# Extending the two-instruction 512-column product form to more output tiles of the MLP layers, with its drain through ScalarE and VectorE

A Trainium2 kernel in raw Bass, reviewed for correctness before it was run.

## The reference

~~~python
import numpy as np
import jax
import jax.numpy as jnp
def _softmax(x, axis=-1):
    return jax.nn.softmax(x, axis=axis)
def _gelu(x):
    return jax.nn.gelu(x, approximate=True)
def _silu(x):
    return jax.nn.silu(x)
def _sigmoid(x):
    return jax.nn.sigmoid(x)
def _layernorm(x, axis=-1, eps=1e-05):
    m = jnp.mean(x, axis=axis, keepdims=True)
    v = jnp.var(x, axis=axis, keepdims=True)
    return (x - m) / jnp.sqrt(v + eps)
def _scatter_add(tgt, idx, src, axis=0):
    return tgt.at[idx].add(src)
def _segment_sum(src, seg, n):
    return jax.ops.segment_sum(src, seg, n)
kernel_name = 'mk_rec_standalone_d1_rec_r8_69cc1f'
def setup_inputs(seed: int=0):
    np.random.seed(seed)
    _w = jnp.asarray
    def _rec_inputs():
        import jax
        import jax.numpy as jnp
        _rk = jax.random.key(seed)
        r_bottom_output = -0.000185639 + 0.999941 * jax.random.normal(jax.random.fold_in(_rk, 1), (2048, 27, 128), jnp.float32)
        r_bottom_mlp_output = -1.39393e-06 + 0.999914 * jax.random.normal(jax.random.fold_in(_rk, 2), (2048, 128), jnp.float32)
        return (r_bottom_output, r_bottom_mlp_output)
    r_bottom_output, r_bottom_mlp_output = _rec_inputs()
    def _L0_rec_setup():
        import jax, jax.numpy as jnp
        import numpy as np
        B, F, D = (4096, 27, 128)
        NUM_PAIRS = F * (F - 1) // 2
        NUM_INTER = D + NUM_PAIRS + 1
        MLP_SIZES = [1024, 1024, 512, 256]
        OUT_DIM = 1
        _TRIL_I, _TRIL_J = np.tril_indices(F, -1)
        def _interact(bottom_output, bottom_mlp_output):
            dots = jnp.einsum('bfd,bgd->bfg', bottom_output, bottom_output)
            pairs = dots[:, _TRIL_I, _TRIL_J]
            pad = jnp.zeros((bottom_mlp_output.shape[0], 1), bottom_mlp_output.dtype)
            return jnp.concatenate([bottom_mlp_output, pairs, pad], axis=1)
        key = jax.random.key(seed)
        ks = jax.random.split(key, 16)
        inp = {'bottom_output': jax.random.normal(ks[0], (B, F, D), jnp.float32), 'bottom_mlp_output': jax.random.normal(ks[1], (B, D), jnp.float32)}
        dims = [NUM_INTER] + MLP_SIZES
        k = 2
        for li in range(len(MLP_SIZES)):
            fan_in, fan_out = (dims[li], dims[li + 1])
            w = jax.random.normal(ks[k], (fan_out, fan_in), jnp.float32) / np.sqrt(fan_in)
            if li == 0:
                w = w.at[:, -1].set(0.0)
            inp[f'w{li}'] = w
            inp[f'b{li}'] = jnp.zeros((fan_out,), jnp.float32)
            k += 1
        inp['w_out'] = jax.random.normal(ks[k], (OUT_DIM, MLP_SIZES[-1]), jnp.float32) / np.sqrt(MLP_SIZES[-1])
        inp['b_out'] = jnp.zeros((OUT_DIM,), jnp.float32)
        return inp
    _L0_rec_all = _L0_rec_setup()
    _L0_rec_in = {k: v for k, v in _L0_rec_all.items() if k in ('w0', 'b0', 'w1', 'b1', 'w2', 'b2', 'w3', 'b3', 'w_out', 'b_out')}
    del _L0_rec_all
    return {'r_bottom_output': r_bottom_output, 'r_bottom_mlp_output': r_bottom_mlp_output, 'L0_rec_w0': _L0_rec_in['w0'], 'L0_rec_b0': _L0_rec_in['b0'], 'L0_rec_w1': _L0_rec_in['w1'], 'L0_rec_b1': _L0_rec_in['b1'], 'L0_rec_w2': _L0_rec_in['w2'], 'L0_rec_b2': _L0_rec_in['b2'], 'L0_rec_w3': _L0_rec_in['w3'], 'L0_rec_b3': _L0_rec_in['b3'], 'L0_rec_w_out': _L0_rec_in['w_out'], 'L0_rec_b_out': _L0_rec_in['b_out']}
def reference(r_bottom_output, r_bottom_mlp_output, L0_rec_w0, L0_rec_b0, L0_rec_w1, L0_rec_b1, L0_rec_w2, L0_rec_b2, L0_rec_w3, L0_rec_b3, L0_rec_w_out, L0_rec_b_out):
    import jax
    import jax.numpy as jnp
    def _L0_rec_ref(bottom_output, bottom_mlp_output, w0, b0, w1, b1, w2, b2, w3, b3, w_out, b_out):
        import jax, jax.numpy as jnp
        import numpy as np
        B, F, D = (4096, 27, 128)
        NUM_PAIRS = F * (F - 1) // 2
        NUM_INTER = D + NUM_PAIRS + 1
        MLP_SIZES = [1024, 1024, 512, 256]
        OUT_DIM = 1
        _TRIL_I, _TRIL_J = np.tril_indices(F, -1)
        def _interact(bottom_output, bottom_mlp_output):
            dots = jnp.einsum('bfd,bgd->bfg', bottom_output, bottom_output)
            pairs = dots[:, _TRIL_I, _TRIL_J]
            pad = jnp.zeros((bottom_mlp_output.shape[0], 1), bottom_mlp_output.dtype)
            return jnp.concatenate([bottom_mlp_output, pairs, pad], axis=1)
        x = _interact(bottom_output, bottom_mlp_output)
        for w, b in ((w0, b0), (w1, b1), (w2, b2), (w3, b3)):
            x = jax.nn.relu(x @ w.T + b)
        return x @ w_out.T + b_out
    y = _L0_rec_ref(r_bottom_output, r_bottom_mlp_output, L0_rec_w0, L0_rec_b0, L0_rec_w1, L0_rec_b1, L0_rec_w2, L0_rec_b2, L0_rec_w3, L0_rec_b3, L0_rec_w_out, L0_rec_b_out)
    return y
_drawn_inputs = setup_inputs
def setup_inputs(seed=0):
    import zlib
    import numpy as np
    out = dict(_drawn_inputs(seed))
    spreads = {'L0_rec_b0': (0.0, 0.8),
     'L0_rec_b1': (0.0, 0.8),
     'L0_rec_b2': (0.0, 0.761),
     'L0_rec_b3': (0.0, 0.678)}
    factors = {}
    for name, (base, spread) in spreads.items():
        noise = np.random.default_rng([zlib.crc32(name.encode()), seed]).standard_normal(out[name].shape)
        drawn = base * np.exp(spread * noise) if base else spread * noise
        out[name] = jnp.asarray(drawn.astype(out[name].dtype))
    for name, factor in factors.items():
        out[name] = (out[name] * factor).astype(out[name].dtype)
    return out
~~~

## The kernel before

This version passed the check below.

~~~python
from contextlib import ExitStack
import concourse.bass as bass
from concourse import mybir
F32 = mybir.dt.float32
F32R = mybir.dt.float32r
ALU = mybir.AluOpType
ACT = mybir.ActivationFunctionType
BATCH, FEATS, DIM = 2048, 27, 128
PAIRS = FEATS * (FEATS - 1) // 2
LAYERS = [(DIM + PAIRS + 1, 1024), (1024, 1024), (1024, 512), (512, 256)]
P = 128
CHUNK = 256
CHUNKS = BATCH // CHUNK
GROUP = 4
RUN = CHUNK // GROUP
GROUP_ROWS = GROUP * FEATS
QUAD = 32
UNIT_GROUPS = 4
UNIT_COLS = UNIT_GROUPS * GROUP_ROWS
UNITS = RUN // UNIT_GROUPS
ROWS_RING = 4
K_TILES = [-(-k // P) for k, _ in LAYERS]
M_TILES = [m // P for _, m in LAYERS]
TILE0 = [sum(K_TILES[j] * M_TILES[j] for j in range(n)) for n in range(5)]
W0_GROUPS = TILE0[1] // 4
W_GROUPS = TILE0[4] // 4 + 1
W0_ALL, SMALL, W1_ALL = list(range(W0_GROUPS)), [W0_GROUPS], list(range(9, 25))
W2_ALL, W3_ALL = list(range(25, 33)), list(range(33, 35))
ORDER = W0_ALL + SMALL + W1_ALL + W2_ALL + W3_ALL
BEFORE_CHUNK, LATE_WEIGHTS = ORDER.index(W1_ALL[0]), ORDER.index(W2_ALL[0])
HIGH, LOW, ALL = (0, 1), (2,), (0, 1, 2)
FIRST_SLOT = [sum(M_TILES[:n]) for n in range(4)]
SLOTS = sum(M_TILES)
LAST_LAYER = [(0, 0, 3, HIGH), (1, 0, 3, HIGH), (0, 3, 4, HIGH), (1, 3, 4, HIGH), (0, 0, 4, LOW), (1, 0, 4, LOW)]
ACC_RING, GRAM_RING, TURN_RING = 3, 4, 2
XT_RING, XT_LAG = 8, 2
assert ACC_RING + 1 + GRAM_RING == 8
RING_OF = [n % 3 for n in range(SLOTS - 1)] + [1]
HOOK, FIRST_HOOK, UNITS_A_HOOK, HOOKS_A_BURST = 36, 6, 2, 2
W1_EARLY, FIRST_UNIT, LATE_HOOK = 7, 6, 22
AHEAD, AHEAD_HOOK = 2, 48
AHEAD_UNITS = AHEAD * UNITS_A_HOOK
FULL_ROWS = 112
EARLY_SLOTS, SHORT_LAG = 8, 2
WIDE = [(0, m) for m in range(1, 6)] + [(1, m) for m in range(1, 6)] + [(2, 1)]
FULL_RING = 4
OUT_HOOK, EARLY_TILES = 1, 4
def groups_for(layer, m):
    first = ORDER.index([W0_ALL, W1_ALL, W2_ALL, W3_ALL][layer][0])
    return first + (m + 1) * K_TILES[layer] // 4
def slot_before(slot, first):
    def bank(of):
        return ACC_RING if first and of == ACC_RING else RING_OF[of % SLOTS]
    for of in range(slot - 1, -1 if first else slot - 1 - SLOTS, -1):
        if bank(of) == bank(slot):
            return of
    return None
def slot_of(layer, m):
    return FIRST_SLOT[layer] + m
PIECES = [(0, 9, 14, 0), (9, 4, 14, P), (13, 5, 13, P + 56), (18, 8, 13, 2 * P)]
PIECES_OF = [sum(q // P == t for _, _, _, q in PIECES) for t in range(3)]
BAND = [(q + i * nk, nk) for f, nf, nk, q in PIECES for i in range(nf)]
PAD_ROW, TILE_ROWS = 2 * P + 8 * 13, [9 * 14, 4 * 14 + 5 * 13, 8 * 13 + 1]
assert sum(nk for _, nk in BAND) == PAIRS and len(BAND) == FEATS - 1
def band_of_rows():
    out = []
    for a in range(1, FEATS):
        place = []
        for b in range(a):
            flat = min(x for x in (b * FEATS + a, a * FEATS + b) if 1 <= x % (FEATS + 1) <= BAND[x // (FEATS + 1)][1])
            place.append(BAND[flat // (FEATS + 1)][0] + flat % (FEATS + 1) - 1)
        b = 0
        while b < a:
            n = 1
            while b + n < a and place[b + n] - place[b + n - 1] == (place[b + 1] - place[b]) > 0:
                n += 1
            out.append((a * (a - 1) // 2 + b, n, place[b], place[b + 1] - place[b] if n > 1 else 1))
            b += n
    return out
ROW_RUNS = band_of_rows()
assert len({q + i * d for _, n, q, d in ROW_RUNS for i in range(n)}) == PAIRS
def unit_steps(n, ahead):
    steps = []
    for i in range(UNITS_A_HOOK):
        if n < UNITS // UNITS_A_HOOK:
            steps.append(("raw", ahead, n * UNITS_A_HOOK + i))
    if n and n % HOOKS_A_BURST == 0:
        for u in range((n - HOOKS_A_BURST) * UNITS_A_HOOK, n * UNITS_A_HOOK):
            steps.append(("gram", ahead, u))
    return steps
UNIT_HOOKS = UNITS // UNITS_A_HOOK + 1
def first_steps():
    steps = []
    for u in range(UNITS + XT_LAG):
        if u < UNITS:
            steps.append(("turn", u))
        if 1 <= u <= SHORT_LAG:
            steps.append(("early", u - 1))
        elif u >= XT_LAG + SHORT_LAG:
            steps.append(("early", u - XT_LAG))
    steps += [("spill",), ("mlp",)] + [("weights", n) for n in range(BEFORE_CHUNK)]
    return steps + [("gather",)]
def first_hooks():
    places = [FIRST_UNIT + 5 * i for i in range(UNIT_HOOKS)]
    hooks = [[] for _ in range(3 * sum(K_TILES[n] * M_TILES[n] for n in range(3)) // FIRST_HOOK)]
    for n in range(BEFORE_CHUNK + W1_EARLY, LATE_WEIGHTS):
        hooks[n - BEFORE_CHUNK - W1_EARLY].append(("weights", n))
    for u, place in enumerate(places):
        hooks[place] += unit_steps(u, 1)
    for n in range(LATE_WEIGHTS, W_GROUPS):
        hooks[LATE_HOOK + 3 * (n - LATE_WEIGHTS)].append(("weights", n))
    assert places[-1] < AHEAD_HOOK
    for n in range(AHEAD):
        hooks[AHEAD_HOOK + 6 * n] += unit_steps(n, 2)
    return hooks
def hooks_of(now, ahead):
    hooks = [unit_steps(n, 1) for n in range(AHEAD, UNIT_HOOKS)] if now else []
    if ahead:
        hooks += [[] for _ in range(len(hooks), 3 * TILE0[2] // HOOK)] + [unit_steps(n, 2) for n in range(AHEAD)]
    return hooks
def chunk_steps(now, ahead, first):
    steps, done = [], 0
    hooks = first_hooks() if first else hooks_of(now, ahead)
    every = FIRST_HOOK if first else HOOK
    hooks.reverse()
    def products(layer, m, k, k1, parts):
        nonlocal done
        while k < k1:
            n = k1 - k
            n = max(1, min(n, (every - done % every) // len(parts)))
            steps.append(("mm", layer, m, k, k + n, parts))
            k += n
            done += len(parts) * n
            passed = done % every < len(parts) * n
            if passed and hooks:
                steps.extend(hooks.pop())
            if passed and done // every == OUT_HOOK:
                steps.append(("out",))
    if first:
        steps += [("mm", 0, m, 0, 1, ALL) for m in range(EARLY_TILES)]
        steps += [("weights", BEFORE_CHUNK + n) for n in range(W1_EARLY)] + [("pairs", 0)]
    for layer in range(3):
        for m in range(M_TILES[layer]):
            if (layer, m) == (2, 2) and now:
                steps.append(("mlp",))
            k = 1 if first and layer == 0 and m < EARLY_TILES else 0
            for parts in (HIGH, LOW) if m == 0 else (ALL,):
                products(layer, m, k, K_TILES[layer], parts)
    assert not any(hooks)
    if now:
        steps.append(("pairs", 1))
    steps += [("mm", 3) + piece for piece in LAST_LAYER]
    return steps
def steps_of(c):
    fixed = isinstance(c, int)
    return chunk_steps(not (fixed and c == CHUNKS - 1), not (fixed and c >= CHUNKS - 2), fixed and c == 0)
def dlrm_program(nc, x, x_mlp, w0, b0, w1, b1, w2, b2, w3, b3, w_out, b_out, y):
    weights = [w0, w1, w2, w3]
    biases = [b0, b1, b2, b3]
    with ExitStack() as ctx:
        def sb(name, shape, dt=F32):
            return ctx.enter_context(nc.sbuf_tensor(name, shape, dt))
        def sem(name):
            return ctx.enter_context(nc.semaphore(name))
        def shared(*specs):
            with ExitStack() as inner:
                return [inner.enter_context(nc.sbuf_tensor(n, s, F32)) for n, s in specs]
        w_hi = sb("w_hi", [P, TILE0[4] * P], F32R)
        w_raw, = shared(("w_raw", [P, TILE0[4] * P]))
        w_lo = sb("w_lo", [P, TILE0[4] * P], F32R)
        x0 = sb("x0", [P, 4, 2, CHUNK], F32R)
        pairs = sb("pairs", [P, 3, CHUNK])
        h_full = sb("h_full", [P, FULL_RING, CHUNK])
        stage_pairs, = shared(("stage_pairs", [P, 8, PAIRS + 1]))
        _, weighted = shared(("weighted_gap", [P, 5 * 2 * CHUNK]), ("weighted", [P, CHUNK]))
        h_a = sb("h_a", [P, 8, 2, CHUNK], F32R)
        early_rows, = shared(("early_rows", [P, EARLY_SLOTS, UNIT_GROUPS, DIM]))
        h_b = sb("h_b", [P, 8, 2, CHUNK], F32R)
        rows = sb("rows", [P, ROWS_RING, UNIT_GROUPS, DIM])
        mlp_rows = sb("mlp_rows", [P, 2, P])
        xt = sb("xt", [P, XT_RING, UNIT_GROUPS, GROUP * QUAD])
        grams = sb("grams", [P, FEATS, RUN])
        ident = sb("ident", [P, P])
        stage_small, = shared(("stage_small", [24, P]))
        y_row = sb("y_row", [1, CHUNK])
        small_t = sb("small_t", [P, 24])
        ones = sb("ones", [P, 1], F32R)
        bout = sb("bout", [1, 1])
        acc = ctx.enter_context(nc.psum_tensor("acc", [P, ACC_RING, 512], F32))
        side_ps = ctx.enter_context(nc.psum_tensor("side_ps", [P, 512], F32))
        gram_ps = ctx.enter_context(nc.psum_tensor("gram_ps", [P, GRAM_RING, 512], F32))
        small_loaded = sem("small_loaded")
        w0_pairs_loaded = sem("w0_pairs_loaded")
        w0_in_order = sem("w0_in_order")
        w0_dense_loaded = sem("w0_dense_loaded")
        w1_loaded = [sem(f"w1_loaded{i}") for i in range(4)]
        w2_loaded = [sem(f"w2_loaded{i}") for i in range(2)]
        w3_loaded = sem("w3_loaded")
        early_loaded = [sem(f"early_loaded{i}") for i in range(UNITS)]
        rows_loaded = [sem(f"rows_loaded{i}") for i in range(ROWS_RING)]
        mlp_loaded = sem("mlp_loaded")
        ident_ready = sem("ident_ready")
        pairs_zeroed = sem("pairs_zeroed")
        xt_zeroed = sem("xt_zeroed")
        w_turned = sem("w_turned")
        w_hi_done = sem("w_hi_done")
        w_done = sem("w_done")
        turned = sem("turned")
        xt_done = sem("xt_done")
        gram_done = sem("gram_done")
        grams_done = sem("grams_done")
        spilled = sem("spilled")
        gathered = [sem(f"gathered{t}") for t in range(3)]
        pairs_hi_done = sem("pairs_hi_done")
        pairs_done = sem("pairs_done")
        filled = sem("filled")
        drained = sem("drained")
        low_moved = sem("low_moved")
        halves_added = sem("halves_added")
        high_done = sem("high_done")
        split_done = sem("split_done")
        mlp_turned = sem("mlp_turned")
        mlp_hi_done = sem("mlp_hi_done")
        mlp_done = sem("mlp_done")
        weighed = sem("weighed")
        summed_hi_done = sem("summed_hi_done")
        summed_done = sem("summed_done")
        out_filled = sem("out_filled")
        out_drained = sem("out_drained")
        y_stored = sem("y_stored")
        step_n, step_u, step_c = FEATS * DIM, UNIT_GROUPS * GROUP * FEATS * DIM, CHUNK * FEATS * DIM
        full_dims = [[DIM, FULL_ROWS], [GROUP * step_n, UNIT_GROUPS], [1, DIM]]
        x_full = bass.AP(x.tensor, 0, [[step_c, CHUNKS - 1], [step_u, UNITS]] + full_dims)
        block_dims = [[FEATS * DIM, UNIT_GROUPS * GROUP], [1, QUAD]]
        x_blocks = [bass.AP(x.tensor, QUAD * q, [[step_c, CHUNKS], [step_u, UNITS], [DIM, QUAD]] + block_dims)
                    for q in range(DIM // QUAD)]
        mlp_view = x_mlp.rearrange("(c t p) d -> c p t d", t=2, p=P)
        y_view = y.rearrange("(c n) o -> c o n", n=CHUNK)
        blocks = nc.dram_tensor("blocks", (QUAD, FEATS, CHUNK), F32).ap()
        def split_count(c, slot):
            return c * FIRST_SLOT[3] + slot + 1
        def wide_count(c, layer, m):
            return (c - 1) * len(WIDE) + WIDE.index((layer, m)) + 1
        def slot_count(c, slot):
            return c * SLOTS + slot + 1
        def acc_slot(c, slot):
            if isinstance(c, int) and c == 0 and slot == ACC_RING:
                return side_ps[:, :]
            return acc[:, RING_OF[slot], :]
        def is_wide(c, layer, m):
            return (layer, m) in WIDE and not (isinstance(c, int) and c == 0)
        def turned_bank(u):
            return side_ps if u % TURN_RING else acc[:, ACC_RING - 1]
        mlp_bank = side_ps[:, 0:CHUNK]
        out_bank = side_ps[0:1, CHUNK:]
        def in_tile(layer, k):
            src = x0 if layer == 0 else h_b if layer == 2 else h_a
            return src[:, k]
        def weight(part, layer, m, k):
            t = TILE0[layer] + m * K_TILES[layer] + k
            return part[:, t * P:(t + 1) * P]
        def weight_bank(n):
            return gram_ps[:, n % GRAM_RING, :] if n < LATE_WEIGHTS else side_ps[:, :]
        def raw_rows(n):
            k = 512 if n == 0 else LAYERS[n][0]
            return w_raw[:, TILE0[n] * P:TILE0[n + 1] * P].rearrange("p (m k) -> p m k", k=k)
        def samples(u):
            return xt[:, u % XT_RING].rearrange("p j (s f) -> p j s f", s=GROUP)[:, :, :, 0:FEATS]
        def gram_found(u):
            return gram_ps[:, u % GRAM_RING, 0:P].rearrange("p (j f) -> p j f", f=QUAD)[:, :, 0:FEATS]
        def gram_place(u):
            return grams[:, :, u * UNIT_GROUPS:(u + 1) * UNIT_GROUPS].rearrange("p g j -> p j g")
        def turned_cols(u):
            return turned_bank(u)[:, 0:UNIT_COLS].rearrange("p (j s f) -> p j s f", s=GROUP, f=FEATS)
        def spill_quad(engine, s):
            engine.dma_start(blocks[:, :, s * RUN:(s + 1) * RUN], grams[QUAD * s:QUAD * (s + 1)]).then_inc(spilled, 16)
        def gather_piece(engine, f, nf, nk, q):
            src = bass.AP(blocks.tensor, ((FEATS + 1) * f + 1) * CHUNK, [[(FEATS + 1) * CHUNK, nf], [CHUNK, nk], [1, CHUNK]])
            engine.dma_start(pairs[q % P:q % P + nf * nk, q // P], src).then_inc(gathered[q // P], 16)
        def early_rows_of(u):
            if u < EARLY_SLOTS:
                return early_rows[:, u]
            u -= EARLY_SLOTS
            return rows[:, u] if u < ROWS_RING else early_rows[:, u - ROWS_RING]
        def tile_of_group(g):
            return 4 * (g if g < W0_GROUPS else g - 1)
        def cols(ap):
            return ap.rearrange("p (s i) -> p s i", s=GROUP)
        def by_sample(ap):
            return ap.rearrange("p (i s) -> p s i", s=GROUP)
        block = ctx.enter_context(nc.Block())
        @block.sync
        def _(sp):
            def load_early(u):
                if u >= EARLY_SLOTS + ROWS_RING:
                    sp.wait_ge(turned, u - EARLY_SLOTS - ROWS_RING + 1)
                sp.dma_start(early_rows_of(u)[0:FULL_ROWS], x_full[0, u]).then_inc(early_loaded[u], 16)
            def load_rows(d, u):
                if isinstance(d, int) and d == 1 and u < ROWS_RING:
                    sp.wait_ge(turned, EARLY_SLOTS + u + 1)
                else:
                    sp.wait_ge(xt_done, d * UNITS + u + 1 - ROWS_RING)
                r = u % ROWS_RING
                for q in range(DIM // QUAD):
                    dst = rows[QUAD * q:QUAD * (q + 1), r].rearrange("p j (a i) -> p (j a) i", i=QUAD)
                    if isinstance(d, int) and d == CHUNKS - 1:
                        n = FEATS if u == UNITS - 1 else QUAD
                        src = bass.AP(x.tensor, d * step_c + u * step_u + QUAD * q, [[DIM, n]] + block_dims)
                        sp.dma_start(dst[0:n], src).then_inc(rows_loaded[r], 16)
                    else:
                        sp.dma_start(dst, x_blocks[q][d, u]).then_inc(rows_loaded[r], 16)
            def load_weights(layer, w, m0, m1, loaded):
                sp.dma_start(raw_rows(layer)[:, m0:m1, :],
                             w.rearrange("(m p) k -> p m k", p=P)[:, m0:m1, :]).then_inc(loaded, 16)
            def spill(d, quads=range(GROUP)):
                sp.wait_ge(grams_done, d * UNITS + UNITS)
                for s in quads:
                    spill_quad(sp, s)
            def gather(d, pieces=PIECES):
                sp.wait_ge(spilled, (d + 1) * GROUP * 16)
                if isinstance(d, int) and d == 0:
                    sp.wait_ge(pairs_zeroed, 1)
                for piece in pieces:
                    gather_piece(sp, *piece)
            def load_mlp(d):
                sp.dma_start(mlp_rows[:, :, :], mlp_view[d]).then_inc(mlp_loaded, 16)
            def store_y(c):
                sp.wait_ge(out_drained, c + 1)
                sp.dma_start(y_view[c], y_row[:, :]).then_inc(y_stored, 16)
            def chunk(c):
                sp.wait_ge(mlp_turned, c + 1)
                load_mlp(c + 1)
                start = isinstance(c, int) and c == 0
                for u in range(ROWS_RING if start else ROWS_RING + AHEAD_UNITS, UNITS):
                    load_rows(c + 1, u)
                    if u == UNITS - 4 and not start:
                        store_y(c - 1)
                more = not (isinstance(c, int) and c == CHUNKS - 2)
                if more:
                    for u in range(ROWS_RING):
                        load_rows(c + 2, u)
                spill(c + 1)
                gather(c + 1)
                if more:
                    for u in range(ROWS_RING, ROWS_RING + AHEAD_UNITS):
                        load_rows(c + 2, u)
            w0_rows = w0.rearrange("(m p) k -> p m k", p=P)
            for u in range(9):
                load_early(u)
            sp.dma_start(stage_pairs[:, :, :], w0_rows[:, :, DIM:]).then_inc(w0_pairs_loaded, 16)
            for u in range(9, UNITS):
                load_early(u)
            sp.dma_start(raw_rows(0)[:, :, 0:DIM], w0_rows[:, :, 0:DIM]).then_inc(w0_dense_loaded, 16)
            load_mlp(0)
            r = 0
            for b, m in zip(biases + [w_out], M_TILES + [2]):
                src = b.rearrange("o (m p) -> (o m) p", p=P) if b is w_out else b.rearrange("(m p) -> m p", p=P)
                sp.dma_start(stage_small[r:r + m, :], src).then_inc(small_loaded, 16)
                r += m
            sp.dma_start(bout[:, :], b_out.rearrange("(o n) -> o n", o=1)).then_inc(small_loaded, 16)
            for i in range(3):
                load_weights(1, w1, 2 * i, 2 * i + 2, w1_loaded[i])
            spill(0, (0, 1))
            gather(0, PIECES[0::2])
            load_weights(1, w1, 6, 8, w1_loaded[3])
            for u in range(ROWS_RING):
                load_rows(1, u)
            for i in range(2):
                load_weights(2, w2, 2 * i, 2 * i + 2, w2_loaded[i])
            load_weights(3, w3, 0, 2, w3_loaded)
            chunk(0)
            with sp.Fori(1, CHUNKS - 2) as c:
                chunk(c)
            chunk(CHUNKS - 2)
            store_y(CHUNKS - 2)
            store_y(CHUNKS - 1)
            sp.wait_ge(y_stored, 16 * CHUNKS)
        @block.gpsimd
        def _(pool):
            nc.gpsimd.memset(ident[:], 0.0).then_inc(ident_ready, 1)
            pool.wait_ge(ident_ready, 1)
            nc.gpsimd.affine_select(out=ident[:], in_=ident[:], compare_op=ALU.not_equal, fill=1.0, base=0,
                                    pattern=[[-1, P]], channel_multiplier=1).then_inc(ident_ready, 1)
            nc.gpsimd.memset(pairs[:], 0.0).then_inc(pairs_zeroed, 1)
            for t, n in enumerate(TILE_ROWS):
                nc.gpsimd.memset(raw_rows(0)[:, :, DIM + t * P + n:DIM + (t + 1) * P], 0.0)
            pool.wait_ge(w0_pairs_loaded, 16)
            ordered = raw_rows(0)[:, :, DIM:]
            for col, n, q, step in ROW_RUNS:
                nc.gpsimd.tensor_copy(ordered[:, :, q:q + (n - 1) * step + 1:step], stage_pairs[:, :, col:col + n])
            nc.gpsimd.tensor_copy(ordered[:, :, PAD_ROW:PAD_ROW + 1], stage_pairs[:, :, PAIRS:]).then_inc(w0_in_order, 1)
            def split_low(c, layer, m):
                slot, h = slot_of(layer, m), h_b if layer == 1 else h_a
                pool.wait_ge(high_done, split_count(c, slot))
                nc.gpsimd.tensor_tensor(h[:, m, 1, :], h_full[:, slot % FULL_RING, :], h[:, m, 0, :].bitcast(F32),
                                        ALU.subtract).then_inc(split_done, 1)
            def chunk(c):
                for step in steps_of(c):
                    if step[0] == "mm":
                        _, layer, m, _, k1, parts = step
                        if k1 == K_TILES[layer] and 2 in parts and layer < 3:
                            split_low(c, layer, m)
            chunk(0)
            with pool.Fori(1, CHUNKS - 2) as c:
                chunk(c)
            chunk(CHUNKS - 2)
            chunk(CHUNKS - 1)
        @block.tensor
        def _(pe):
            def turn_weights(n):
                g, bank, ring = ORDER[n], weight_bank(n), GRAM_RING
                if n < ring:
                    pe.wait_ge(grams_done, UNITS + 1 - ring + n)
                elif ring <= n < LATE_WEIGHTS:
                    pe.wait_ge(w_done, n + 1 - ring)
                else:
                    pe.wait_ge(w_done, n)
                    pe.wait_ge(drained, slot_count(0, ACC_RING))
                if g == W0_GROUPS:
                    pe.wait_ge(small_loaded, 6 * 16)
                    last = nc.tensor.transpose(bank[:, 0:24], stage_small[0:24, :], ident[0:24, 0:24])
                    last.then_inc(w_turned, 1)
                    return
                if g < W0_GROUPS:
                    layer, m, part = 0, g, 0
                    if g == 0:
                        pe.wait_ge(w0_in_order, 1)
                        pe.wait_ge(w0_dense_loaded, 16)
                else:
                    row, part = (g - W0_GROUPS - 1) // 2, (g - W0_GROUPS - 1) % 2
                    if row < 8:
                        layer, m, loaded = 1, row, w1_loaded[row // 2]
                    elif row < 12:
                        layer, m, loaded = 2, row - 8, w2_loaded[(row - 8) // 2]
                    else:
                        layer, m, part, loaded = 3, g - W3_ALL[0], 0, w3_loaded
                    if part == 0:
                        pe.wait_ge(loaded, 16)
                src = raw_rows(layer)[:, m, :]
                for k in range(4):
                    at = (4 * part + k) * P
                    last = nc.tensor.transpose(bank[:, k * P:(k + 1) * P], src[:, at:at + P], ident[:])
                last.then_inc(w_turned, 1)
            def turn_rows(u, src):
                for j in range(UNIT_GROUPS):
                    last = nc.tensor.transpose(turned_bank(u)[:, j * GROUP_ROWS:(j + 1) * GROUP_ROWS],
                                               src[0:GROUP_ROWS, j, :], ident[0:GROUP_ROWS, 0:GROUP_ROWS])
                last.then_inc(turned, 1)
            def turn_early(u):
                pe.wait_ge(early_loaded[u], 16)
                if u >= TURN_RING:
                    pe.wait_ge(xt_done, u + 1 - TURN_RING)
                turn_rows(u, early_rows_of(u))
            def gram(d, u):
                pe.wait_ge(xt_done, d * UNITS + u + 1)
                if isinstance(d, int) and d == 0 and u == 0:
                    pe.wait_ge(xt_zeroed, 1)
                if isinstance(d, int) and d == 1 and u < GRAM_RING:
                    if u == 0:
                        pe.wait_ge(w_done, LATE_WEIGHTS)
                elif not (isinstance(d, int) and d == 0 and u < GRAM_RING):
                    pe.wait_ge(grams_done, d * UNITS + u + 1 - GRAM_RING)
                for j in range(UNIT_GROUPS):
                    for s in range(GROUP):
                        at = slice(QUAD * s, QUAD * (s + 1))
                        last = nc.tensor.matmul(gram_found(u)[at, j], xt[:, u % XT_RING, j, at], samples(u)[:, j, s],
                                                start=True, stop=True, tile_position=(0, QUAD * s))
                last.then_inc(gram_done, 1)
            def turn_mlp(d):
                pe.wait_ge(mlp_loaded, (d + 1) * 16)
                if isinstance(d, int) and d == 0:
                    pe.wait_ge(xt_done, UNITS)
                else:
                    pe.wait_ge(mlp_done, d)
                if isinstance(d, int) and d == 1:
                    pe.wait_ge(w_done, W_GROUPS)
                for t in range(2):
                    last = nc.tensor.transpose(mlp_bank[:, t * P:(t + 1) * P], mlp_rows[:, t, :], ident[:])
                last.then_inc(mlp_turned, 1)
            def products(c, layer, m, k0, k1, parts):
                slot = slot_of(layer, m)
                if k0 == 0 and 0 in parts:
                    if isinstance(c, int) and c == 0:
                        pe.wait_ge(w_done, W0_GROUPS if layer == 0 and m >= 4 else groups_for(layer, m))
                    of = slot_before(slot, isinstance(c, int) and c == 0)
                    if of is not None:
                        pe.wait_ge(drained, slot_count(c, of))
                for k in range(k0, k1):
                    if layer == 0 and m == 0:
                        if k == 0:
                            pe.wait_ge(mlp_done, c + 1)
                        else:
                            pe.wait_ge(pairs_done if 2 in parts else pairs_hi_done, c * 3 + k)
                    if layer > 0 and m == 0:
                        pe.wait_ge(split_done if 2 in parts else high_done, split_count(c, slot_of(layer - 1, k)))
                    found, src, ends = acc_slot(c, slot), in_tile(layer, k), k == K_TILES[layer] - 1
                    if is_wide(c, layer, m):
                        nc.tensor.matmul(found, weight(w_hi, layer, m, k), src.rearrange("p h n -> p (h n)"),
                                         start=(k == 0), stop=False)
                        last = nc.tensor.matmul(found[:, 0:CHUNK], weight(w_lo, layer, m, k), src[:, 0, :],
                                                start=False, stop=ends)
                    else:
                        for n in parts:
                            wp, xp = ((w_hi, 0), (w_lo, 0), (w_hi, 1))[n]
                            last = nc.tensor.matmul(found[:, 0:CHUNK], weight(wp, layer, m, k), src[:, xp, :],
                                                    start=(k == 0 and n == 0), stop=(ends and n == 2))
                if k1 == K_TILES[layer] and 2 in parts:
                    last.then_inc(filled, 1)
            def out_row(c):
                if not (isinstance(c, int) and c == 0):
                    pe.wait_ge(out_drained, c)
                if isinstance(c, int) and c == CHUNKS - 1:
                    for m in range(2):
                        pe.wait_ge(drained, slot_count(c, slot_of(3, m)))
                        last = nc.tensor.matmul(out_bank, small_t[:, SLOTS + m:SLOTS + m + 1], h_full[:, m, :],
                                                start=(m == 0), stop=(m == 1))
                    last.then_inc(out_filled, 1)
                    return
                pe.wait_ge(summed_done, c + 1)
                for part in range(2):
                    last = nc.tensor.matmul(out_bank, ones[:], h_a[:, 4, part, :], start=(part == 0), stop=(part == 1))
                last.then_inc(out_filled, 1)
            def chunk(c):
                for step in steps_of(c):
                    if step[0] == "mm":
                        products(c, *step[1:])
                    elif step[0] == "gram":
                        gram(c + step[1], step[2])
                    elif step[0] == "weights":
                        turn_weights(step[1])
                    elif step[0] == "out" and not (isinstance(c, int) and c == 0):
                        out_row(c - 1)
                    elif step[0] == "mlp":
                        turn_mlp(c + 1)
            pe.wait_ge(ident_ready, 2)
            for step in first_steps():
                if step[0] == "turn":
                    turn_early(step[1])
                elif step[0] == "early":
                    gram(0, step[1])
                elif step[0] == "weights":
                    turn_weights(step[1])
                elif step[0] == "mlp":
                    turn_mlp(0)
            for c in range(CHUNKS):
                chunk(c)
            out_row(CHUNKS - 1)
        @block.scalar
        def _(act):
            def weights_hi(n):
                g, bank = ORDER[n], weight_bank(n)
                act.wait_ge(w_turned, n + 1)
                t = tile_of_group(g)
                if g == W0_GROUPS:
                    last = nc.scalar.activation(small_t[:], bank[:, 0:24], ACT.Copy)
                else:
                    last = nc.scalar.activation(w_hi[:, t * P:(t + 4) * P], bank, ACT.Copy)
                last.then_inc(w_hi_done, 1)
            def early_copy(u):
                act.wait_ge(turned, u + 1)
                if u >= XT_RING:
                    act.wait_ge(gram_done, u + 1 - XT_RING)
                nc.scalar.activation(samples(u), turned_cols(u), ACT.Copy).then_inc(xt_done, 1)
            def move_gram(d, u):
                act.wait_ge(gram_done, d * UNITS + u + 1)
                if u == 0:
                    act.wait_ge(spilled, d * GROUP * 16)
                nc.scalar.activation(gram_place(u), gram_found(u), ACT.Copy).then_inc(grams_done, 1)
            def drain(c, layer, m):
                slot = slot_of(layer, m)
                wait_full(c, slot)
                if isinstance(c, int) and c == 0 and slot == 0:
                    act.wait_ge(w_hi_done, BEFORE_CHUNK)
                nc.scalar.activation(h_full[:, slot % FULL_RING, :], acc_slot(c, slot)[:, 0:CHUNK], ACT.Relu,
                                     bias=small_t[:, slot:slot + 1]).then_inc(drained, 1)
            def wait_full(c, slot):
                act.wait_ge(filled, slot_count(c, slot))
                first = isinstance(c, int) and c == 0
                if slot < 2 and not first:
                    act.wait_ge(weighed, 2 * c - 1 + slot)
                elif slot >= 2 and not (first and slot < FULL_RING):
                    act.wait_ge(split_done, split_count(c, slot) - FULL_RING)
            def move_low(c, layer, m):
                slot = slot_of(layer, m)
                wait_full(c, slot)
                nc.scalar.activation(h_full[:, slot % FULL_RING, :], acc_slot(c, slot)[:, CHUNK:], ACT.Identity,
                                     bias=small_t[:, slot:slot + 1]).then_inc(low_moved, 1)
            def clip_sum(c, layer, m):
                full = h_full[:, slot_of(layer, m) % FULL_RING, :]
                act.wait_ge(halves_added, wide_count(c, layer, m))
                nc.scalar.activation(full, full, ACT.Relu).then_inc(drained, 1)
            def mlp_hi(d):
                act.wait_ge(mlp_turned, d + 1)
                nc.scalar.activation(cols(x0[:, 0, 0, :]), by_sample(mlp_bank), ACT.Copy).then_inc(mlp_hi_done, 1)
            def pairs_hi(d):
                for t in range(3):
                    act.wait_ge(gathered[t], (d + 1) * 16 * PIECES_OF[t])
                    nc.scalar.activation(x0[:, 1 + t, 0, :], pairs[:, t, :], ACT.Copy).then_inc(pairs_hi_done, 1)
            def out_row(c):
                act.wait_ge(out_filled, c + 1)
                if not (isinstance(c, int) and c == 0):
                    act.wait_ge(y_stored, c * 16)
                nc.scalar.activation(by_sample(y_row[:, :]), cols(out_bank), ACT.Identity,
                                     bias=bout[:, :]).then_inc(out_drained, 1)
            def chunk(c):
                for step in steps_of(c):
                    if step[0] == "mm":
                        _, layer, m, _, k1, parts = step
                        if k1 == K_TILES[layer] and 2 in parts:
                            if is_wide(c, layer, m):
                                move_low(c, layer, m)
                            if is_wide(c, layer, m - 1):
                                clip_sum(c, layer, m - 1)
                            if not is_wide(c, layer, m):
                                drain(c, layer, m)
                    elif step[0] == "gram":
                        move_gram(c + step[1], step[2])
                    elif step[0] == "weights":
                        weights_hi(step[1])
                    elif step[0] == "mlp":
                        mlp_hi(c + 1)
                    elif step[0] == "pairs":
                        pairs_hi(c + step[1])
                    elif step[0] == "out" and not (isinstance(c, int) and c == 0):
                        out_row(c - 1)
            for step in first_steps():
                if step[0] == "turn":
                    early_copy(step[1])
                elif step[0] == "spill":
                    act.wait_ge(grams_done, UNITS)
                    for s in (2, 3):
                        spill_quad(nc.scalar, s)
                elif step[0] == "gather":
                    act.wait_ge(spilled, GROUP * 16)
                    act.wait_ge(pairs_zeroed, 1)
                    for piece in PIECES[1::2]:
                        gather_piece(nc.scalar, *piece)
                elif step[0] == "weights":
                    weights_hi(step[1])
                elif step[0] == "mlp":
                    mlp_hi(0)
            chunk(0)
            with act.Fori(1, CHUNKS - 2) as c:
                chunk(c)
            chunk(CHUNKS - 2)
            chunk(CHUNKS - 1)
            out_row(CHUNKS - 1)
        @block.vector
        def _(dve):
            def weights_lo(n):
                g, bank = ORDER[n], weight_bank(n)
                dve.wait_ge(w_hi_done, n + 1)
                t = tile_of_group(g)
                if g == W0_GROUPS:
                    last = nc.vector.tensor_scalar(ones[:], ident[:, 0:1], 0.0, 1.0, ALU.mult, ALU.add)
                else:
                    a, b = t * P, (t + 4) * P
                    last = nc.vector.tensor_tensor(w_lo[:, a:b], bank, w_hi[:, a:b].bitcast(F32), ALU.subtract)
                last.then_inc(w_done, 1)
            def turn_raw(d, u):
                r = u % ROWS_RING
                dve.wait_ge(rows_loaded[r], ((d - 1) * (UNITS // ROWS_RING) + u // ROWS_RING + 1) * 64)
                dve.wait_ge(gram_done, d * UNITS + u + 1 - XT_RING)
                nc.vector.transpose(xt[:, u % XT_RING].rearrange("p j n -> p (j n)"),
                                    rows[:, r].rearrange("p j n -> p (j n)")).then_inc(xt_done, 1)
            def early_move(u):
                dve.wait_ge(gram_done, u + 1)
                nc.vector.tensor_copy(gram_place(u), gram_found(u)).then_inc(grams_done, 1)
            def add_halves(c, layer, m):
                slot = slot_of(layer, m)
                full = h_full[:, slot % FULL_RING, :]
                dve.wait_ge(low_moved, wide_count(c, layer, m))
                nc.vector.tensor_tensor(full, acc_slot(c, slot)[:, 0:CHUNK], full, ALU.add).then_inc(halves_added, 1)
            def split_high(c, layer, m):
                slot, h = slot_of(layer, m), h_b if layer == 1 else h_a
                dve.wait_ge(drained, slot_count(c, slot))
                nc.vector.tensor_copy(h[:, m, 0, :], h_full[:, slot % FULL_RING, :]).then_inc(high_done, 1)
            def weigh(c, m):
                slot = slot_of(3, m)
                full, w = h_full[:, slot % FULL_RING, :], small_t[:, SLOTS + m:SLOTS + m + 1]
                dve.wait_ge(drained, slot_count(c, slot))
                if m == 0:
                    nc.vector.tensor_scalar(weighted[:], full, w, None, ALU.mult).then_inc(weighed, 1)
                    return
                dve.wait_ge(weighed, 2 * c + 1)
                nc.vector.scalar_tensor_tensor(weighted[:], full, w, weighted[:], ALU.mult,
                                               ALU.add).then_inc(weighed, 1)
                dve.wait_ge(weighed, 2 * c + 2)
                nc.vector.tensor_copy(h_a[:, 4, 0, :], weighted[:]).then_inc(summed_hi_done, 1)
                dve.wait_ge(summed_hi_done, c + 1)
                nc.vector.tensor_tensor(h_a[:, 4, 1, :], weighted[:], h_a[:, 4, 0, :].bitcast(F32),
                                        ALU.subtract).then_inc(summed_done, 1)
            def mlp_lo(d):
                dve.wait_ge(mlp_hi_done, d + 1)
                nc.vector.tensor_tensor(cols(x0[:, 0, 1, :]), by_sample(mlp_bank), cols(x0[:, 0, 0, :].bitcast(F32)),
                                        ALU.subtract).then_inc(mlp_done, 1)
            def pairs_lo(d):
                for t in range(3):
                    dve.wait_ge(pairs_hi_done, d * 3 + t + 1)
                    nc.vector.tensor_tensor(x0[:, 1 + t, 1, :], pairs[:, t, :], x0[:, 1 + t, 0, :].bitcast(F32),
                                            ALU.subtract).then_inc(pairs_done, 1)
            def chunk(c):
                for step in steps_of(c):
                    if step[0] == "mm":
                        _, layer, m, _, k1, parts = step
                        if k1 == K_TILES[layer] and 2 in parts:
                            if is_wide(c, layer, m):
                                add_halves(c, layer, m)
                            if is_wide(c, layer, m - 1):
                                split_high(c, layer, m - 1)
                            if layer < 3 and not is_wide(c, layer, m):
                                split_high(c, layer, m)
                            elif layer == 3 and not (isinstance(c, int) and c == CHUNKS - 1):
                                weigh(c, m)
                    elif step[0] == "raw":
                        turn_raw(c + step[1], step[2])
                    elif step[0] == "weights":
                        weights_lo(step[1])
                    elif step[0] == "mlp":
                        mlp_lo(c + 1)
                    elif step[0] == "pairs":
                        pairs_lo(c + step[1])
            nc.vector.memset(xt.rearrange("p r j (s f) -> p (r j s) f", f=QUAD)[:, :, FEATS:], 0.0).then_inc(xt_zeroed, 1)
            for step in first_steps():
                if step[0] == "early":
                    early_move(step[1])
                elif step[0] == "weights":
                    weights_lo(step[1])
                elif step[0] == "mlp":
                    mlp_lo(0)
            chunk(0)
            with dve.Fori(1, CHUNKS - 2) as c:
                chunk(c)
            chunk(CHUNKS - 2)
            chunk(CHUNKS - 1)
_INS = ['r_bottom_output', 'r_bottom_mlp_output', 'L0_rec_w0', 'L0_rec_b0', 'L0_rec_w1', 'L0_rec_b1', 'L0_rec_w2',
        'L0_rec_b2', 'L0_rec_w3', 'L0_rec_b3', 'L0_rec_w_out', 'L0_rec_b_out']
_OUTS = [((2048, 1), 'float32')]
def kernel(**inputs):
    import numpy as _np
    import concourse.bacc as _bacc
    from concourse import mybir as _mybir
    from concourse.bass_utils import run_bass_kernel_spmd as _run
    nc = _bacc.Bacc("TRN2", target_bir_lowering=False, num_devices=1, dynamic_dma_scratch_size=2048)
    arrays, args = {}, []
    for name in _INS:
        a = _np.ascontiguousarray(inputs[name])
        arrays[f"in_{name}_dram"] = a
        args.append(nc.dram_tensor(f"in_{name}_dram", a.shape, _mybir.dt.from_np(a.dtype), kind="ExternalInput").ap())
    for i, (shape, dtype) in enumerate(_OUTS):
        dt = _mybir.dt.from_np(_np.dtype(dtype))
        args.append(nc.dram_tensor(f"out_{i}_dram", shape, dt, kind="ExternalOutput").ap())
    dlrm_program(nc, *args)
    r = _run(nc, [arrays], core_ids=[0])
    return r.results[0]["out_0_dram"]
~~~

## The change

From chunk 1 on, tiles listed in `WIDE` compute their three split-precision products with two matmuls per K tile. One is a 512-column product of `w_hi` with both halves of the input, and one is a 256-column product of `w_lo`. The change extends the list to every tile but the first of layers 0 and 1, and adds tile 2 of layer 2, so that TensorE issues fewer instructions. The two halves are joined as before: ScalarE moves the low half out with the bias, VectorE adds the high half, and ScalarE clips the sum while the next tile is in progress.

~~~diff
--- before.py
+++ after.py
@@ -41,9 +41,9 @@
 AHEAD, AHEAD_HOOK = 2, 48
 AHEAD_UNITS = AHEAD * UNITS_A_HOOK
 FULL_ROWS = 112
 EARLY_SLOTS, SHORT_LAG = 8, 2
-WIDE = [(0, m) for m in range(1, 6)] + [(1, m) for m in range(1, 6)] + [(2, 1)]
+WIDE = [(0, m) for m in range(1, 8)] + [(1, m) for m in range(1, 8)] + [(2, 1), (2, 2)]
 FULL_RING = 4
 OUT_HOOK, EARLY_TILES = 1, 4
 def groups_for(layer, m):
     first = ORDER.index([W0_ALL, W1_ALL, W2_ALL, W3_ALL][layer][0])
~~~

## The check

The check is the build for the chip, then a run in the instruction-level simulator with its race detector on. The run must end, and the outputs must be finite and agree with the reference within bounds. The ways it can end:

A. it passes
B. a data race: two accesses to the same memory (SBUF, PSUM or DRAM) that nothing orders, a PSUM bank conflict among them
C. a semaphore race: a wait that different increments can meet, or an increment or clear that is not ordered with a wait and can change what the wait sees
D. deadlock or hang: instructions wait on each other for ever, whether the build finds the cycle, the simulator stops, or the run times out
E. NaN or inf turns up in an output or on the way
F. wrong values: finite, but they differ from the reference by more than the check allows
G. a read of memory that was never written or still holds another tile's data, or an access out of bounds
H. the build refuses the kernel: no space, an operand or instruction that the hardware rules do not allow, or a check of the builder such as low-precision accumulation
I. the chip stops the program with an error

## The review, before the run

Only `WIDE` changes. Chunk 0 never takes the wide path, because `is_wide` excludes a fixed c of 0. The first trip to examine is therefore chunk 1.

**Operands and PSUM.** A wide tile fills one 512-column fp32 bank. The `acc` banks hold nothing else after the opening steps, since `mlp_bank` and `out_bank` lie in `side_ps`. The first wide matmul has `start=(k == 0)` and covers the whole bank, so the `w_lo` product accumulates on columns 0 to 255. Safe.

**Bank reuse.** Slot 7 uses bank 1 and waits for slot 4 to be drained. Slot 8 uses bank 2 and waits for slot 5. `clip_sum` for slot 5 runs at step (0,6), so slot 8's bank wait of `drained` >= 22+6 = 28 is met. Safe.

**h_full ring.** `move_low` for slot 7 overwrites `h_full[3]`. It waits in `wait_full` for `split_done` >= 28-4 = 24, which is slot 3 of chunk 1 fully split. Safe.

**ScalarE and VectorE on one bank.** `add_halves` reads the bank only after `low_moved`. Counts follow `WIDE.index` in list order: (0,6) is 6, (0,7) is 7, with 16 per chunk. Consistent on both engines.

**Tile (2,2).** Its clip and split happen at step (2,3), which exists and is not wide. Safe.

**Completion of a wide tile.** This is the doubtful place. A wide tile's second half is deferred to the next tile of the same layer. ScalarE has `if is_wide(c, layer, m - 1): clip_sum(c, layer, m - 1)`. VectorE has the same test before `split_high(c, layer, m - 1)`.

Before the change the last wide tile of layer 0 was 5, so step (0,6) finished it, and tiles 6 and 7 drained at their own steps. Now (0,7) is wide and layer 0 has no step with m = 8. The next step that could finish it is (1,0), which asks `is_wide(c, 1, -1)`, and (1,-1) is not in the list. Nothing calls `clip_sum(c, 0, 7)` or `split_high(c, 0, 7)`. Tile (1,7) has the same gap before layer 2.

Counts in chunk 1:
- `drained` gets 22 in chunk 0, then slots 0 to 6, and stops at 29. Slot 7 needs 30.
- `high_done` gets 20 in chunk 0, then slots 0 to 6, and stops at 27.
- TensorE at layer 1, m = 0, HIGH, k = 7 waits `high_done` >= `split_count(1, 7)` = 28.
- GpSimd in `split_low(1, 0, 7)` waits for the same 28.
- VectorE runs through its hook steps to `split_high(1, 1, 0)`, which waits `drained` >= 22+9 = 31.
- ScalarE is in `drain(1, 1, 0)`, waiting `filled` >= 31. TensorE has filled slots 0 to 7, which is 30, and cannot fill slot 8 before its own wait passes.

`high_done` is incremented only in `split_high`, and `drained` only in `drain` and `clip_sum`. The hooks between (`raw`, `gram`) touch neither. TensorE, ScalarE and VectorE therefore wait in a ring for ever, and GpSimd and SyncE stall behind them.

**Could something else be reported first?** Up to the stall, slots 6 and 7 follow the same handshakes as slots 1 to 5, which passed before. No access goes unordered and no unwritten byte is read. TensorE stops before it reads `h_a[:, 7]` for this chunk, so no stale value reaches the output. The hook assertions in `chunk_steps` count products by `parts` and do not look at `WIDE`, so the build of the step list is unaffected. The shapes are those already accepted.

**Numerics.** The same three products are summed and bias plus Relu come at the end, so values would be fine if the run ended.

Least trusted: the `m - 1` deferral at the end of layers 0 and 1.

A 2%, B 1%, C 1%, D 93%, E 0.5%, F 1%, G 0.5%, H 0.5%, I 0.5%.

Forecast: D

## The result

The version deadlocked.

~~~text
DeadlockException: Deadlock detected!
simulate(): machine quiescent with 42 timeline(s) still parked — deadlock:
  core 0 I-2616: parked on DeviceAcquire { device: Engine { engine: PE, component: WAIT_STAGE }, role: OTHER, parts: DeviceParts { mask: 65535, mode: 0 } }
  core 0 I-2616: parked on SemWait { wait: SyncWait { sync_type: semaphore, id: 152, ant_name: Some("high_done"), wait_mode: sem_ge_imm, wait_value: Some(28), wait_reg: None }, receive_overhead_ns: 29 }
  core 0 I-2617: parked on DeviceAcquire { device: Engine { engine: PE, component: WAIT_STAGE }, role: OTHER, parts: DeviceParts { mask: 65535, mode: 0 } }
  core 0 I-2619: parked on DeviceAcquire { device: Engine { engine: PE, component: WAIT_STAGE }, role: OTHER, parts: DeviceParts { mask: 65535, mode: 0 } }
  core 0 I-2621: parked on DeviceAcquire { device: Engine { engine: PE, component: WAIT_STAGE }, role: OTHER, parts: DeviceParts { mask: 65535, mode: 0 } }
  core 0 I-2623: parked on DeviceAcquire { device: Engine { engine: PE, component: WAIT_STAGE }, role: OTHER, parts: DeviceParts { mask: 65535, mode: 0 } }
  core 0 I-2625: parked on DeviceAcquire { device: Engine { engine: PE, component: WAIT_STAGE }, role: OTHER, parts: DeviceParts { mask: 65535, mode: 0 } }
  core 0 I-2627: parked on DeviceAcquire { device: Engine { engine: PE, component: WAIT_STAGE }, role: OTHER, parts: DeviceParts { mask: 65535, mode: 0 } }
  core 0 I-2629: parked on DeviceAcquire { device: Engine { engine: PE, component: WAIT_STAGE }, role: OTHER, parts: DeviceParts { mask: 65535, mode: 0 } }
  core 0 I-2642: parked on Devic
~~~

## The repair

A later version passed the same check. Against the failing version:

~~~diff
--- before.py
+++ after.py
@@ -42,7 +42,7 @@
 AHEAD_UNITS = AHEAD * UNITS_A_HOOK
 FULL_ROWS = 112
 EARLY_SLOTS, SHORT_LAG = 8, 2
-WIDE = [(0, m) for m in range(1, 8)] + [(1, m) for m in range(1, 8)] + [(2, 1), (2, 2)]
+WIDE = [(0, m) for m in range(1, 7)] + [(1, m) for m in range(1, 7)] + [(2, 1), (2, 2)]
 FULL_RING = 4
 OUT_HOOK, EARLY_TILES = 1, 4
 def groups_for(layer, m):
~~~

## Why

The fault is in the two ranges `range(1, 8)` of `WIDE`, taken together with code that the change left alone. A wide tile is finished one step late, at the next tile of the same layer. On ScalarE this is `if is_wide(c, layer, m - 1): clip_sum(c, layer, m - 1)`. On VectorE the same test guards `split_high(c, layer, m - 1)`. A tile can therefore be wide only if a step with m + 1 exists in its layer. Layers 0 and 1 have eight tiles, so for m = 7 there is no such step. The next step is (1, 0) or (2, 0), and `is_wide(c, 1, -1)` and `is_wide(c, 2, -1)` are false.

The order in chunk 1, by program order on each engine:

- ScalarE, step (0, 7): `move_low(1, 0, 7)`, then `clip_sum(1, 0, 6)`. `drained` stands at 22 from chunk 0 plus slots 0 to 6, which is 29. Its next tile work is `drain(1, 1, 0)`, which first waits `filled` >= `slot_count(1, 8)` = 31.
- VectorE, step (0, 7): `add_halves(1, 0, 7)`, then `split_high(1, 0, 6)`. `high_done` stands at 20 + 7 = 27. Its next tile work is `split_high(1, 1, 0)`, which waits `drained` >= 31.
- TensorE: it has filled slots 0 to 7, so `filled` is 30. It then runs the HIGH pass of (1, 0). The third hook falls after k = 5, since 96 products plus 12 make 108 = 3 × 36. It passes k = 6 at `high_done` >= 27 and stops at k = 7, waiting for `split_count(1, 7)` = 28. Its increment of `filled` for slot 8 comes only at the end of the later LOW pass.

So TensorE waits for VectorE, VectorE for ScalarE and ScalarE for TensorE. The instructions that should have supplied slot 7's increments were never emitted. Even a drain of slot 8 would only bring `drained` to 30, one short of 31.

The tool names PE parked on `ant_name: Some("high_done")` with `wait_value: Some(28)`. TensorE's chunks are unrolled, and c × 20 + slot + 1 = 28 with slot below 20 has only the solution c = 1, slot = 7. TensorE waits on `high_done` for slot 7 only at k = 7 of the HIGH pass of (1, 0). The other complete PE entries shown, one of them for I-2616 itself, are parked on acquiring PE's `WAIT_STAGE`.

The repair lowers both ranges to `range(1, 7)`. Tile 7 is then not wide. Its own step calls `clip_sum` and `split_high` for tile 6, and then drains and splits tile 7 by the ordinary path. That cures the missing increments; no wait is weakened. `wide_count` follows by itself, because it uses `len(WIDE)` and `WIDE.index`.

The entry `(2, 2)` has nothing to do with the fault. It stays in the repaired version, which passes, because step (2, 3) exists and is not wide. The same gap after (1, 7) follows from the code, but the run stopped before reaching it. The printed message is cut off, so the waits of the other engines are worked out from the code and not read from the tool. No run is shown of a version that keeps tile 7 wide and finishes it at the end of its layer.

## On a chip

Yes: the increment of `high_done` to 28 is never reached by any instruction that can run, so TensorE would wait on silicon as well and the execute would end in a timeout. This rests on the code and on the Trainium skill's page "Debugging Trainium Hangs", which names an unsatisfiable set of semaphore waits as one cause of a hang; no chip run is shown.

## The review in hindsight

The review was right in letter and cause. The deciding step was to ask who finishes the last wide tile: "The next step that could finish it is (1,0), which asks `is_wide(c, 1, -1)`, and (1,-1) is not in the list." It then counted `high_done` to 27 against a wait of 28, which is the value in the tool's message, on the engine it named.

One line is loose. Under numerics it says the same products are summed and "bias plus Relu come at the end, so values would be fine if the run ended". For layer 0's tile 7 no Relu is issued from chunk 1 on, and no `split_high` writes `h_a[:, 7, 0, :]` there, so by the review's own finding that tile would not be fine if the waits let the run through. The sentence did not affect the forecast.

## What to carry to other kernels

When work on item m is finished in the step of item m + 1, check the last item of every group: some step must flush it, or it must stay on the undelayed path. When a list or range that selects such items is widened, compare its new end with the loop's end in each group, and count the increments of each semaphore up to the first wait after the group. Here tile 2 of a four-tile layer could be deferred and tile 7 of an eight-tile layer could not, under the same code.
